# A change to a kernel

A Trainium2 kernel in Tile for eight cores. Each change is traced through the code before it is run; then its result is given, and at the end why.

## The inputs

From the reference program:

~~~python
kernel_name = 'mk_adj_resnorm_d1_adj_r2_240e25'
_drawn_inputs = setup_float32
def setup_float32(seed: int=0):
    np.random.seed(seed)
    _w = jnp.asarray
    def _rec_inputs():
        import jax
        import jax.numpy as jnp
        _gk = jax.random.key(0)
        x = -0.0002928 + 1 * jax.random.normal(jax.random.fold_in(_gk, 1), (3327, 512), jnp.float32)
        _w = (1.0 + jnp.arange(3327, dtype=jnp.float32)) ** (-0.5)
        _w = _w / _w.mean()
        _pij = jnp.clip(0.00120228 * _w[:, None] * _w[None, :], 0.0, 1.0)
        _a = jax.random.uniform(jax.random.fold_in(_gk, 2), (3327, 3327)) < _pij
        _af = _a.astype(jnp.float32)
        adj = _af
        return (x, adj)
    x, adj = _rec_inputs()
    def _L0_gnn_setup():
        import jax, jax.numpy as jnp
        import numpy as np
        import math
        SENT_DIM = 512
        N_SENT = 2048
        key = jax.random.key(0)
        ks = jax.random.split(key, 8)
        D = SENT_DIM
        s = 1.0 / math.sqrt(D)
        return {'sent_embed': jax.random.normal(ks[0], (N_SENT, D), dtype=jnp.float32), 'adj_tensor': jax.random.randint(ks[1], (N_SENT, N_SENT), 0, 2).astype(jnp.float32), 'W_q': jax.random.uniform(ks[2], (D, D), jnp.float32, -s, s), 'b_q': jax.random.uniform(ks[3], (D,), jnp.float32, -s, s), 'W_k': jax.random.uniform(ks[4], (D, D), jnp.float32, -s, s), 'b_k': jax.random.uniform(ks[5], (D,), jnp.float32, -s, s), 'W_v': jax.random.uniform(ks[6], (D, D), jnp.float32, -s, s), 'b_v': jax.random.uniform(ks[7], (D,), jnp.float32, -s, s)}
    _L0_gnn_all = _L0_gnn_setup()
    _L0_gnn_in = {k: v for k, v in _L0_gnn_all.items() if k in ('W_q', 'b_q', 'W_k', 'b_k', 'W_v', 'b_v')}
    del _L0_gnn_all
    return {'x': x, 'adj': adj, 'L0_gnn_W_q': _L0_gnn_in['W_q'], 'L0_gnn_b_q': _L0_gnn_in['b_q'], 'L0_gnn_W_k': _L0_gnn_in['W_k'], 'L0_gnn_b_k': _L0_gnn_in['b_k'], 'L0_gnn_W_v': _L0_gnn_in['W_v'], 'L0_gnn_b_v': _L0_gnn_in['b_v']}
def setup_float32(seed=0):
    import zlib
    import numpy as np
    out = dict(_drawn_inputs(seed))
    spreads = {}
    factors = {'L0_gnn_b_q': 28.826, 'L0_gnn_b_k': 64.0, 'L0_gnn_b_v': 3.276}
    for name, (base, spread) in spreads.items():
        noise = np.random.default_rng([zlib.crc32(name.encode()), seed]).standard_normal(out[name].shape)
        drawn = base * np.exp(spread * noise) if base else spread * noise
        out[name] = jnp.asarray(drawn.astype(out[name].dtype))
    for name, factor in factors.items():
        out[name] = (out[name] * factor).astype(out[name].dtype)
    return out
def setup_inputs():
    return {k: jnp.asarray(v).astype(jnp.bfloat16) for k, v in setup_float32(0).items()}
~~~

## The kernel

This version passes the check below.

~~~python
import math
from concourse import mybir
import concourse.bass as bass
from concourse.masks import make_identity
F = mybir.dt.float32
B = mybir.dt.bfloat16
A = mybir.AluOpType
AF = mybir.ActivationFunctionType
AX = mybir.AxisListType
N = 3327
D = 512
R = 416
NT = 26
SCALE = 1.0 / math.sqrt(D)
NEG = -10000.0
DEP = mybir.DependencyInfo(mybir.DependencyClass.Sync, mybir.DependencyReason.DATA)
LOW = -3.0e38
def input_shard_spec():
    return {}
def kernel(tc, ins, outs):
    nc = tc.nc
    x, adj, out = ins["x"], ins["adj"], outs[0]
    wq, bq = ins["L0_gnn_W_q"], ins["L0_gnn_b_q"]
    wk, bk = ins["L0_gnn_W_k"], ins["L0_gnn_b_k"]
    wv, bv = ins["L0_gnn_W_v"], ins["L0_gnn_b_v"]
    groups = [list(range(8))]
    PS = bass.MemoryType.PSUM
    with (
        tc.tile_pool(name="const", bufs=1) as cp,
        tc.tile_pool(name="work", bufs=2) as wp,
        tc.tile_pool(name="ps_s", bufs=2, space=PS) as ps_s,
        tc.tile_pool(name="ps_t", bufs=2, space=PS) as ps_t,
        tc.tile_pool(name="ps_a", bufs=1, space=PS) as ps_a,
        tc.tile_pool(name="ps_m", bufs=1, space=PS) as ps_m,
        tc.manual_schedule(engines={mybir.EngineType.PE}),
    ):
        ident = cp.tile([128, 128], B, name="ident")
        make_identity(nc, ident[:])
        warm = cp.tile([128, 512], B, name="warm")
        nc.vector.memset(warm[:], 0.0)
        identf = cp.tile([128, 128], F, name="identf")
        ef = cp.tile([128, 32], F, name="ef")
        eb = cp.tile([128, 32], B, name="eb")
        ef4 = cp.tile([128, 4, 32], F, name="ef4")
        ones_b = cp.tile([1, 128], B, name="ones_b")
        one_f = cp.tile([1, 1], F, name="one_f")
        halfneg = cp.tile([128, 1], F, name="halfneg")
        wqk = cp.tile([128, 8, D], B, name="wqk")
        wq_sb, wk_sb = wqk[:, 0:4, :], wqk[:, 4:8, :]
        wv_sb = cp.tile([128, 4, D], B, name="wv_sb")
        bq_sb = cp.tile([128, 4], B, name="bq_sb")
        bk_sb = cp.tile([128, 4], B, name="bk_sb")
        bv_sb = cp.tile([1, D], B, name="bv_sb")
        nc.scalar.dma_start(out=wq_sb, in_=wq.rearrange("(p c) d -> p c d", c=4))
        nc.scalar.dma_start(out=bq_sb[:], in_=bq.rearrange("(p c) -> p c", c=4))
        nc.scalar.dma_start(out=bk_sb[:], in_=bk.rearrange("(p c) -> p c", c=4))
        nc.scalar.dma_start(out=bv_sb[:], in_=bv.rearrange("(o d) -> o d", o=1))
        pid = nc.sync.partition_id()
        r0 = nc.sync.snap(pid * R)
        r3 = nc.s_assert_within(
            nc.sync.snap(r0 + 384 - pid // 7), 383, N - 32,
            skip_runtime_bounds_check_because="the core index is at most 7, and at 7 the row is 3295",
        )
        x_own = cp.tile([128, 3, D], B, name="x_own")
        x_own3 = cp.tile([32, D], B, name="x_own3")
        nc.sync.dma_start(
            out=x_own[:], in_=x[bass.ds(r0, 384), :].rearrange("(t p) d -> p t d", p=128)
        )
        nc.sync.dma_start(out=x_own3[:], in_=x[bass.ds(r3, 32), :])
        nc.sync.dma_start(out=wk_sb, in_=wk.rearrange("(p c) d -> p c d", c=4))
        adj_t = [cp.tile([128, 8 * R], B, name=f"adj{t}") for t in range(3)]
        adj3 = cp.tile([128, 2 * R], B, name="adj3")
        x_sb = cp.tile([128, NT, D], B, name="x_sb")
        x_rem = cp.tile([64, 4, D], B, name="x_rem")
        nc.sync.dma_start(out=adj_t[0][:, 0:N], in_=adj[bass.ds(r0, 128), :])
        pw = ps_m.tile([128, 512], F, name="misc")
        for k in range(10):
            nc.tensor.matmul(pw[:], lhsT=warm[:, 0:128], rhs=warm[:], start=True, stop=True)
        xoT = cp.tile([128, 4, R], B, name="xoT")
        for t in range(4):
            w = 128 if t < 3 else 32
            src = x_own[:, t, :] if t < 3 else x_own3[:]
            pt = ps_t.tile([128, 8, 128], B, name="pt")
            for c in range(4):
                nc.tensor.transpose(
                    pt[:, c, 0:w], src[:, c * 128 : (c + 1) * 128], ident[0:w, 0:w]
                )
            eng = nc.vector.tensor_copy if t % 2 == 0 else nc.scalar.copy
            eng(out=xoT[:, :, t * 128 : t * 128 + w], in_=pt[:, 0:4, 0:w])
        xA = cp.tile([128, 4, 8, 256], B, name="xA")
        xB = cp.tile([128, 4, 8, 160], B, name="xB")
        with tc.collective(replica_groups=groups, shared_outs=[xA[:], xB[:]], sems=2) as cc:
            i0 = cc.remote_dma_broadcast_einops(
                xA[:], xoT[:, :, 0:256], remote_sem=cc.sems[0], repeat="R p c i -> S p c R i"
            )
            i1 = cc.remote_dma_broadcast_einops(
                xB[:], xoT[:, :, 256:416], remote_sem=cc.sems[1], repeat="R p c i -> S p c R i"
            )
            cc.wait_inc(cc.sems[0], i0, acquire=[xA[:]])
            cc.wait_inc(cc.sems[1], i1, acquire=[xB[:]])
        xo3r = cp.tile([128, 4, 128], B, name="xo3r")
        for g in range(4):
            nc.gpsimd.tensor_copy(out=xo3r[:, :, 32 * g : 32 * g + 32], in_=xoT[:, :, 384:416])
        nc.vector.tensor_copy(out=identf[:], in_=ident[:])
        nc.vector.tensor_reduce(
            out=ef[:], in_=identf[:].rearrange("p (g i) -> p i g", g=4), axis=AX.X, op=A.add
        )
        nc.vector.tensor_copy(out=eb[:], in_=ef[:])
        nc.gpsimd.tensor_copy(out=ef4[:], in_=ef[:, None, :].to_broadcast([128, 4, 32]))
        nc.vector.memset(ones_b[:], 1.0)
        nc.vector.memset(one_f[:], 1.0)
        nc.vector.memset(halfneg[:], -0.5)
        m1 = cp.tile([128, 4, D], B, name="m1")
        for h in range(2):
            pm = ps_s.tile([128, 2, 512], F, name="s")
            for k in range(2):
                m = 2 * h + k
                for c in range(4):
                    nc.tensor.matmul(
                        pm[:, k, :],
                        lhsT=wq_sb[:, c, m * 128 : (m + 1) * 128],
                        rhs=wk_sb[:, c, :],
                        start=(c == 0),
                        stop=(c == 3),
                    )
            if h == 0:
                gate = nc.vector.tensor_copy(out=m1[:, 0:2, :], in_=pm[:])
            else:
                nc.vector.tensor_copy(out=m1[:, 2, :], in_=pm[:, 0, :])
                nc.scalar.copy(out=m1[:, 3, :], in_=pm[:, 1, :])
        def wt_b(pv, wt, bt):
            for m in range(4):
                for c in range(4):
                    nc.tensor.matmul(
                        pv[:, m : m + 1],
                        lhsT=wt[:, c, m * 128 : (m + 1) * 128],
                        rhs=bt[:, c : c + 1],
                        start=(c == 0),
                        stop=(c == 3),
                    )
        w_sb = cp.tile([128, 4], F, name="w_sb")
        pv = ps_m.tile([128, 512], F, name="misc")
        wt_b(pv, wk_sb, bq_sb)
        nc.vector.tensor_scalar_mul(out=w_sb[:], in0=pv[:, 0:4], scalar1=SCALE)
        qT = cp.tile([128, 4, R], B, name="qT")
        for h in range(2):
            pq = ps_s.tile([128, 2, 512], F, name="s")
            for c in range(4):
                for k in range(2):
                    m = 2 * h + k
                    nc.tensor.matmul(
                        pq[:, k, 0:R],
                        lhsT=m1[:, c, m * 128 : (m + 1) * 128],
                        rhs=xoT[:, c, :],
                        start=(c == 0),
                        stop=(c == 3),
                    )
            nc.scalar.activation(
                out=qT[:, 2 * h, :], in_=pq[:, 0, 0:R], func=AF.Identity,
                bias=w_sb[:, 2 * h : 2 * h + 1], scale=SCALE,
            )
            nc.vector.tensor_scalar(
                out=qT[:, 2 * h + 1, :], in0=pq[:, 1, 0:R], scalar1=SCALE,
                scalar2=w_sb[:, 2 * h + 1 : 2 * h + 2], op0=A.mult, op1=A.add,
            )
        u_sb = cp.tile([128, 4], B, name="u_sb")
        pu = ps_m.tile([128, 512], F, name="misc")
        wt_b(pu, wq_sb, bk_sb)
        nc.vector.tensor_copy(out=u_sb[:], in_=pu[:, 0:4])
        c_sb = cp.tile([128, 4], F, name="c_sb")
        pc = ps_m.tile([128, 512], F, name="misc")
        for t in range(4):
            for c in range(4):
                lhs = xoT[:, c, t * 128 : (t + 1) * 128] if t < 3 else xo3r[:, c, :]
                nc.tensor.matmul(
                    pc[:, t : t + 1], lhsT=lhs, rhs=u_sb[:, c : c + 1], start=(c == 0), stop=False
                )
            for c in range(4):
                nc.tensor.matmul(
                    pc[:, t : t + 1],
                    lhsT=bq_sb[:, c : c + 1].to_broadcast([128, 128]),
                    rhs=bk_sb[:, c : c + 1],
                    start=False,
                    stop=(c == 3),
                )
        nc.vector.tensor_scalar_mul(out=c_sb[:], in0=pc[:, 0:4], scalar1=SCALE)
        def late(**kw):
            d = nc.sync.dma_start(**kw)
            tc.add_manual_dep(d.ins, gate.ins.name, DEP, reason="the all-gather goes first")
        xr = x[0:2912, :].rearrange("(r i) d -> i r d", i=R)
        xA_sb = x_sb[:, 0:16, :].rearrange("p (r t) d -> p t r d", t=2)
        for t in range(2):
            late(out=xA_sb[:, t, 0:4, :], in_=xr[128 * t : 128 * t + 128, 0:4])
        late(out=adj_t[1][:, 0:N], in_=adj[bass.ds(r0 + 128, 128), :])
        for t in range(2):
            late(out=xA_sb[:, t, 4:7, :], in_=xr[128 * t : 128 * t + 128, 4:7])
        late(out=x_sb[:, 14:16, :], in_=x[2912:3168, :].rearrange("(t p) d -> p t d", p=128))
        late(out=x_sb[:, 16:23, :], in_=xr[256:384])
        late(out=x_sb[:, 23, :], in_=x[3168:3296, :])
        for r in range(8):
            n = 32 if r < 7 else 31
            rows = x[R * r + 384 : R * r + 384 + n, :]
            late(out=x_sb[32 * (r % 4) : 32 * (r % 4) + n, 24 + r // 4, :], in_=rows)
        late(out=adj_t[2][:, 0:N], in_=adj[bass.ds(r0 + 256, 128), :])
        late(out=wv_sb[:], in_=wv.rearrange("(c p) d -> p c d", p=128))
        for r in range(8):
            n = 32 if r < 7 else 31
            rows = x[R * r + 384 : R * r + 384 + n, :]
            late(out=x_rem[32 * (r % 2) : 32 * (r % 2) + n, r // 2, :], in_=rows)
        nc.vector.memset(adj3[96:128, 2 * R - 1 : 2 * R], 0.0)
        for g in range(4):
            n = 2 * R if g < 3 else 2 * R - 1
            late(
                out=adj3[32 * g : 32 * g + 32, 0:n],
                in_=adj[bass.ds(r3, 32), 2 * R * g : 2 * R * g + n],
            )
        xBr = cp.tile([128, 4, 8, 32], B, name="xBr")
        nc.scalar.copy(out=xBr[:, :, 0:7, :], in_=xB[:, :, 0:7, 128:160])
        nc.scalar.copy(out=xBr[:, :, 7, 0:31], in_=xB[:, :, 7, 129:160])
        nc.gpsimd.memset(xBr[:, :, 7, 31:32], 0.0)
        wvT = cp.tile([128, 4, D], B, name="wvT")
        def build_wvT():
            for e in range(4):
                pt = ps_t.tile([128, 8, 128], B, name="pt")
                for c in range(4):
                    nc.tensor.transpose(
                        pt[:, c, :], wv_sb[:, e, c * 128 : (c + 1) * 128], ident[:]
                    )
                nc.scalar.copy(out=wvT[:, :, e * 128 : (e + 1) * 128], in_=pt[:, 0:4, :])
        CH = [(0, 1024), (1024, 2048), (2048, 3072), (3072, N)]
        def columns(c, k, b):
            if k < 2:
                r = 4 * k + 2 * b
                return xA[:, c, r : r + 2, :].rearrange("p r i -> p (r i)"), 512
            if k == 2:
                return xB[:, c, 4 * b : 4 * b + 4, 0:128], 512
            return xBr[:, c, :, :].rearrange("p r i -> p (r i)")[:, 0:255], 255
        def adj_view(a, k):
            v = a[:].rearrange("p (r i) -> p r i", i=R)
            if k < 2:
                return v[:, 4 * k : 4 * k + 4, 0:256], 256
            if k == 2:
                return v[:, :, 256:384], 128
            return None, 32
        def masked_max(m, e, dst, n, acc):
            nc.vector.tensor_scalar(
                out=e[:, 0:n], in0=m[:, 0:n], scalar1=0.0, scalar2=NEG, op0=A.is_equal, op1=A.mult
            )
            nc.vector.tensor_tensor_reduce(
                out=dst, in0=m[:, 0:n], in1=e[:, 0:n], scale=1.0, scalar=LOW,
                op0=A.add, op1=A.max, accum_out=acc,
            )
        def S_chunk(t, k, tt, mx):
            lo, hi = CH[k]
            n = hi - lo
            sp = ps_s.tile([128, 2, 512], F, name="s")
            spf = sp[:].rearrange("p a b -> p (a b)")
            nb = 2 if k < 3 else 1
            for c in range(4):
                for b in range(nb):
                    rhs, w = columns(c, k, b)
                    nc.tensor.matmul(
                        sp[:, b, 0:w], lhsT=qT[:, c, t * 128 : (t + 1) * 128], rhs=rhs,
                        start=(c == 0), stop=(c == 3),
                    )
            m_sb = wp.tile([128, 1024], F, name="m_sb")
            e_sb = wp.tile([128, 1024], F, name="e_sb", bufs=1)
            a = adj_t[t][:].rearrange("p (r i) -> p r i", i=R)
            def p1(o, i0, i1):
                nc.vector.scalar_tensor_tensor(
                    out=o, in0=i0, scalar=c_sb[:, t : t + 1], in1=i1, op0=A.add, op1=A.mult
                )
            if k < 3:
                i1, w = adj_view(adj_t[t], k)
                p1(
                    m_sb[:, 0:n].rearrange("p (r i) -> p r i", i=w),
                    spf[:, 0:n].rearrange("p (r i) -> p r i", i=w), i1,
                )
            else:
                p1(
                    m_sb[:, 0:224].rearrange("p (r i) -> p r i", i=32),
                    spf[:, 0:224].rearrange("p (r i) -> p r i", i=32), a[:, 0:7, 384:416],
                )
                p1(m_sb[:, 224:255], spf[:, 224:255], a[:, 7, 384:415])
            masked_max(m_sb, e_sb, tt[:, lo:hi], n, mx[:, k : k + 1])
        def softmax_begin():
            return wp.tile([128, N], F, name="tt"), wp.tile([128, 4], F, name="mx")
        def exp_chunks(tt, P, ls, nm, ks):
            for k in ks:
                lo, hi = CH[k]
                nc.scalar.activation(
                    out=P[:, lo:hi], in_=tt[:, lo:hi], func=AF.Exp, bias=nm[:], scale=1.0,
                    accum_out=ls[:, k : k + 1],
                )
        def neg_max(mx):
            nm = wp.tile([128, 1], F, name="nm")
            nc.vector.tensor_reduce(out=nm[:], in_=mx, axis=AX.X, op=A.max, negate=True)
            return nm
        def softmax_end(tt, mx):
            nm = neg_max(mx[:])
            P = wp.tile([128, N], B, name="P")
            ls = wp.tile([128, 4], F, name="ls")
            exp_chunks(tt, P, ls, nm, range(4))
            l = wp.tile([128, 1], F, name="l")
            nc.vector.tensor_reduce(out=l[:], in_=ls[:], axis=AX.X, op=A.add)
            rl = wp.tile([128, 1], F, name="rl")
            nc.vector.reciprocal(out=rl[:], in_=l[:])
            return P, rl
        def T_chunk(P, pT, b):
            cnt = min(8, NT - b)
            pt = ps_t.tile([128, 8, 128], B, name="pt")
            for k in range(cnt):
                lo = (b + k) * 128
                hi = min(lo + 128, N)
                nc.tensor.transpose(pt[0 : hi - lo, k, :], P[:, lo:hi], ident[:])
            if cnt == 8:
                eng = nc.vector.tensor_copy if b == 0 else nc.scalar.copy
                eng(out=pT[:, b : b + 8, :], in_=pt[:])
            else:
                nc.scalar.copy(out=pT[:, b, :], in_=pt[:, 0, :])
                nc.scalar.copy(out=pT[0:127, b + 1, :], in_=pt[0:127, 1, :])
        def AX_chunk(ax, pT, b, first=0, last=NT - 1):
            for j in range(b, min(b + 8, NT)):
                k = 128 if j < NT - 1 else 127
                nc.tensor.matmul(
                    ax[:], lhsT=pT[0:k, j, :], rhs=x_sb[0:k, j, :], start=(j == first), stop=(j == last)
                )
        def finish(cc, t, y_ps, x_res, w):
            h = wp.tile([128, D], F, name="h", bufs=1)
            nc.vector.scalar_tensor_tensor(
                out=h[0:w], in0=y_ps[0:w], scalar=0.0, in1=x_res, op0=A.max, op1=A.add
            )
            st = wp.tile([128, 6], F, name="st")
            nc.vector.bn_stats(out=st[0:w], in_=h[0:w])
            mv = wp.tile([128, 2], F, name="mv")
            nc.vector.bn_aggr(out=mv[0:w], in_=st[0:w])
            rs = wp.tile([128, 1], F, name="rs")
            nc.vector.tensor_scalar_add(out=rs[0:w], in0=mv[0:w, 1:2], scalar1=1e-5)
            nc.gpsimd.tensor_tensor(out=rs[0:w], in0=rs[0:w], in1=halfneg[0:w], op=A.pow)
            o = wp.tile([w, D], B, name=f"o{w}", bufs=2 if w == 128 else 1)
            nc.vector.tensor_scalar(
                out=o[:], in0=h[0:w], scalar1=mv[0:w, 0:1], scalar2=rs[0:w], op0=A.subtract, op1=A.mult
            )
            rc, sem = rcs[t], cc.sems[t % 2]
            inc = cc.remote_dma_broadcast_einops(rc, o[:], remote_sem=sem, repeat="R p f -> S p R f")
            cc.wait_inc(sem, inc, acquire=[rc])
            lo = 128 * t
            nc.sync.dma_start(
                out=out[0:2912, :].rearrange("(r i) d -> i r d", i=R)[lo : lo + w], in_=rc[:, 0:7, :]
            )
            if t < 3:
                nc.sync.dma_start(out=out[2912 + lo : 2912 + lo + w, :], in_=rc[:, 7, :])
            else:
                nc.sync.dma_start(out=out[N - 31 : N, :], in_=rc[1:32, 7, :])
        def project_T(axn, w):
            aT = wp.tile([128, 4, 128], B, name="aT")
            if w == 128:
                pab = ps_t.tile([128, 8, 128], B, name="pt")
                for c in range(4):
                    nc.tensor.transpose(pab[:, c, :], axn[:, c * 128 : (c + 1) * 128], ident[:])
                nc.scalar.copy(out=aT[:], in_=pab[:, 0:4, :])
            else:
                pa = ps_m.tile([128, 512], F, name="misc")
                for c in range(4):
                    nc.tensor.matmul(
                        pa[:, c * 32 : (c + 1) * 32], lhsT=axn[:, c * 128 : (c + 1) * 128], rhs=eb[:],
                        start=True, stop=True,
                    )
                nc.vector.tensor_copy(
                    out=aT[:, :, 0:w], in_=pa[:, 0:128].rearrange("p (c i) -> p c i", c=4)
                )
            return aT
        def project_y(cc, t, aT):
            w = 128 if t < 3 else 32
            y = ps_m.tile([128, 512], F, name="misc")
            nc.tensor.matmul(y[0:w], lhsT=ones_b[:, 0:w], rhs=bv_sb[:], start=True, stop=False)
            for c in range(4):
                nc.tensor.matmul(y[0:w], lhsT=aT[:, c, 0:w], rhs=wvT[:, c, :], start=False, stop=(c == 3))
            finish(cc, t, y, x_own[:, t, :] if t < 3 else x_own3[:], w)
        def AX_end(ax, rl):
            axn = wp.tile([128, D], B, name="axn")
            nc.scalar.activation(out=axn[:], in_=ax[:], func=AF.Copy, scale=rl[:])
            return axn
        def S_small():
            sp = ps_s.tile([128, 2, 512], F, name="s")
            for c in range(4):
                for b in range(3):
                    for g in range(4):
                        if b == 0:
                            rhs = xA[:, c, 2 * g : 2 * g + 2, :].rearrange("p r i -> p (r i)")
                            dst = sp[32 * g : 32 * g + 32, 0, :]
                        elif b == 1:
                            rhs = xB[:, c, 2 * g : 2 * g + 2, 0:128]
                            dst = sp[32 * g : 32 * g + 32, 1, 0:256]
                        else:
                            rhs = xBr[:, c, 2 * g : 2 * g + 2, :].rearrange("p r i -> p (r i)")
                            dst = sp[32 * g : 32 * g + 32, 1, 256:320]
                        nc.tensor.matmul(
                            dst, lhsT=qT[:, c, 384:416], rhs=rhs, start=(c == 0 and b < 2),
                            stop=(c == 3), tile_position=(0, 32 * g), skip_group_check=(b > 0),
                        )
            spf = sp[:].rearrange("p a b -> p (a b)")
            tt = wp.tile([128, N], F, name="tt")
            mx = wp.tile([128, 4], F, name="mx")
            m_sb = wp.tile([128, 1024], F, name="m_sb")
            e_sb = wp.tile([128, 1024], F, name="e_sb", bufs=1)
            a3 = adj3[:].rearrange("p (r i) -> p r i", i=R)
            n = 2 * R
            for lo, w, i0 in ((0, 256, 0), (512, 128, 256), (768, 32, 384)):
                nc.vector.scalar_tensor_tensor(
                    out=m_sb[:, lo : lo + 2 * w].rearrange("p (r i) -> p r i", i=w),
                    in0=spf[:, lo : lo + 2 * w].rearrange("p (r i) -> p r i", i=w),
                    scalar=c_sb[:, 3:4], in1=a3[:, :, i0 : i0 + w], op0=A.add, op1=A.mult,
                )
            nc.vector.memset(m_sb[96:128, n - 1 : n], LOW)
            masked_max(m_sb, e_sb, tt[:, 0:n], n, mx[:, 0:1])
            return tt, mx
        def S_small_end(tt, mx):
            n = 2 * R
            pmx = ps_m.tile([128, 512], F, name="misc")
            nc.tensor.transpose(pmx[0:1, 0:128], mx[:, 0:1], identf[:])
            m32 = wp.tile([1, 32], F, name="m32")
            nc.vector.tensor_reduce(
                out=m32[:], in_=pmx[0:1, 0:128].rearrange("p (g i) -> p i g", g=4), axis=AX.X, op=A.max,
                negate=True,
            )
            m128 = wp.tile([1, 4, 32], F, name="m128")
            nc.vector.tensor_copy(out=m128[:], in_=m32[:, None, :].to_broadcast([1, 4, 32]))
            pm2 = ps_m.tile([128, 512], F, name="misc")
            nc.tensor.matmul(
                pm2[:, 0:1], lhsT=m128[:].rearrange("p a b -> p (a b)"), rhs=one_f[:], start=True, stop=True
            )
            nm = wp.tile([128, 1], F, name="nm")
            nc.vector.tensor_copy(out=nm[:], in_=pm2[:, 0:1])
            P = wp.tile([128, N], B, name="P")
            ls = wp.tile([128, 4], F, name="ls")
            nc.scalar.activation(
                out=P[:, 0:n], in_=tt[:, 0:n], func=AF.Exp, bias=nm[:], scale=1.0, accum_out=ls[:, 0:1]
            )
            pl = ps_m.tile([128, 512], F, name="misc")
            nc.tensor.matmul(
                pl[:, 0:1], lhsT=ef4[:].rearrange("p a b -> p (a b)"), rhs=ls[:, 0:1], start=True, stop=True
            )
            rl = wp.tile([128, 1], F, name="rl")
            nc.vector.reciprocal(out=rl[:], in_=pl[:, 0:1])
            return P, rl
        def T_small(P):
            pt = ps_t.tile([128, 8, 128], B, name="pt")
            for k in range(6):
                nc.tensor.transpose(pt[:, k, :], P[:, k * 128 : (k + 1) * 128], ident[:])
            nc.tensor.transpose(pt[0:64, 6, :], P[:, 768:832], ident[:])
            pT = wp.tile([128, NT, 128], B, name="pT")
            nc.vector.tensor_copy(out=pT[:, 0:6, :], in_=pt[:, 0:6, :])
            nc.vector.tensor_copy(out=pT[0:64, 6, :], in_=pt[0:64, 6, :])
            return pT
        def AX_small(ax, pT, ks):
            for k in ks:
                for g in range(4):
                    if k < 4:
                        kk, rhs = 128, x_sb[:, 2 * (2 * g + k // 2) + k % 2, :]
                    elif k < 6:
                        kk, rhs = 128, x_sb[:, 16 + 2 * g + k - 4, :]
                    else:
                        kk = 64 if g < 3 else 63
                        rhs = x_rem[0:kk, g, :]
                    nc.tensor.matmul(
                        ax[32 * g : 32 * g + 32, :], lhsT=pT[0:kk, k, 32 * g : 32 * g + 32], rhs=rhs,
                        start=(k == 0), stop=(k == 6), tile_position=(0, 32 * g),
                    )
        def new_pT():
            return wp.tile([128, NT, 128], B, name="pT")
        def new_ax():
            return ps_a.tile([128, 512], F, name="ax")
        rc1 = cp.tile([128, 8, D], B, name="rc1")
        rc2 = cp.tile([128, 8, D], B, name="rc2")
        rcs = [wqk[:], rc1[:], rc2[:], wqk[0:32]]
        tt, mx = softmax_begin()
        P = wp.tile([128, N], B, name="P")
        ls = wp.tile([128, 4], F, name="ls")
        S_chunk(0, 0, tt, mx)
        S_chunk(0, 1, tt, mx)
        nm0 = neg_max(mx[:, 0:2])
        exp_chunks(tt, P, ls, nm0, (0, 1))
        S_chunk(0, 2, tt, mx)
        S_chunk(0, 3, tt, mx)
        nm = neg_max(mx[:])
        exp_chunks(tt, P, ls, nm, (2, 3))
        corr = wp.tile([128, 1], F, name="corr")
        nc.scalar.activation(out=corr[:], in_=nm0[:], func=AF.Exp, bias=nm[:], scale=-1.0)
        pT, ax = new_pT(), new_ax()
        nxt = softmax_begin()
        S_chunk(1, 0, *nxt)
        T_chunk(P, pT, 0)
        T_chunk(P, pT, 8)
        S_chunk(1, 1, *nxt)
        AX_chunk(ax, pT, 0, 0, 15)
        S_chunk(1, 2, *nxt)
        AX_chunk(ax, pT, 8, 0, 15)
        ax_a = wp.tile([128, D], F, name="h", bufs=1)
        nc.scalar.copy(out=ax_a[:], in_=ax[:])
        S_chunk(1, 3, *nxt)
        P1, rl1 = softmax_end(*nxt)
        nxt = softmax_begin()
        S_chunk(2, 0, *nxt)
        ax = new_ax()
        T_chunk(P, pT, 16)
        T_chunk(P, pT, 24)
        S_chunk(2, 1, *nxt)
        AX_chunk(ax, pT, 16, 16)
        AX_chunk(ax, pT, 24, 16)
        l = wp.tile([128, 1], F, name="l")
        l2 = wp.tile([128, 2], F, name="l2")
        nc.vector.tensor_reduce(
            out=l2[:], in_=ls[:].rearrange("p (a b) -> p a b", b=2), axis=AX.X, op=A.add
        )
        nc.vector.scalar_tensor_tensor(
            out=l[:], in0=l2[:, 0:1], scalar=corr[:], in1=l2[:, 1:2], op0=A.mult, op1=A.add
        )
        rl = wp.tile([128, 1], F, name="rl")
        nc.vector.reciprocal(out=rl[:], in_=l[:])
        nc.vector.scalar_tensor_tensor(
            out=ax_a[:], in0=ax_a[:], scalar=corr[:], in1=ax[:], op0=A.mult, op1=A.add
        )
        axn = wp.tile([128, D], B, name="axn")
        nc.scalar.activation(out=axn[:], in_=ax_a[:], func=AF.Copy, scale=rl[:])
        P, rl = P1, rl1
        with tc.collective(replica_groups=groups, shared_outs=[wqk[:], rc1[:]], sems=2) as cc:
            pT, ax = new_pT(), new_ax()
            T_chunk(P, pT, 0)
            T_chunk(P, pT, 8)
            S_chunk(2, 2, *nxt)
            build_wvT()
            AX_chunk(ax, pT, 0)
            aT = project_T(axn, 128)
            S_chunk(2, 3, *nxt)
            P2, rl2 = softmax_end(*nxt)
            T_chunk(P, pT, 16)
            AX_chunk(ax, pT, 8)
            project_y(cc, 0, aT)
            nxt = S_small()
            T_chunk(P, pT, 24)
            AX_chunk(ax, pT, 16)
            AX_chunk(ax, pT, 24)
            axn = AX_end(ax, rl)
            P, rl = P2, rl2
            pT, ax = new_pT(), new_ax()
            T_chunk(P, pT, 0)
            T_chunk(P, pT, 8)
            aT = project_T(axn, 128)
            AX_chunk(ax, pT, 0)
            project_y(cc, 1, aT)
        with tc.collective(replica_groups=groups, shared_outs=[rc2[:], wqk[0:32]], sems=2) as cc:
            T_chunk(P, pT, 16)
            AX_chunk(ax, pT, 8)
            P3, rl3 = S_small_end(*nxt)
            T_chunk(P, pT, 24)
            AX_chunk(ax, pT, 16)
            AX_chunk(ax, pT, 24)
            axn = AX_end(ax, rl)
            pT3, ax3 = T_small(P3), new_ax()
            aT = project_T(axn, 128)
            AX_small(ax3, pT3, range(0, 3))
            project_y(cc, 2, aT)
            AX_small(ax3, pT3, range(3, 7))
            axn = AX_end(ax3, rl3)
            project_y(cc, 3, project_T(axn, 32))
~~~

## The check

Each version is built for the chip and then run in the instruction-level simulator with its race detector on. The run must end, and the outputs must be finite and agree with the reference within bounds. A version can fail by a data race, a semaphore race, a deadlock, NaN or inf, wrong values, a read of memory that it has not written, or a refusal by the build. The simulator fills memory that was never written with NaN and refuses most reads of bytes that still belong to an earlier tile. Tile gives a tile its slot at its first write; tiles of one tag take their slots in the order in which the code first writes them, while other ready work may be reordered; a deadlock over slots is found when the kernel is built.

## Change 1, to the kernel above

~~~diff
--- before.py
+++ after.py
@@ -32,7 +32,7 @@
         tc.tile_pool(name="ps_t", bufs=2, space=PS) as ps_t,
         tc.tile_pool(name="ps_a", bufs=1, space=PS) as ps_a,
         tc.tile_pool(name="ps_m", bufs=1, space=PS) as ps_m,
-        tc.manual_schedule(engines={mybir.EngineType.PE}),
+        tc.manual_schedule(engines={mybir.EngineType.PE, mybir.EngineType.Pool}),
     ):
         ident = cp.tile([128, 128], B, name="ident")
         make_identity(nc, ident[:])
@@ -341,7 +341,7 @@
             nc.vector.tensor_scalar(
                 out=o[:], in0=h[0:w], scalar1=mv[0:w, 0:1], scalar2=rs[0:w], op0=A.subtract, op1=A.mult
             )
-            rc, sem = rcs[t], cc.sems[t % 2]
+            rc, sem = rcs[t], cc.sems[t]
             inc = cc.remote_dma_broadcast_einops(rc, o[:], remote_sem=sem, repeat="R p f -> S p R f")
             cc.wait_inc(sem, inc, acquire=[rc])
             lo = 128 * t
@@ -473,7 +473,8 @@
             return ps_a.tile([128, 512], F, name="ax")
         rc1 = cp.tile([128, 8, D], B, name="rc1")
         rc2 = cp.tile([128, 8, D], B, name="rc2")
-        rcs = [wqk[:], rc1[:], rc2[:], wqk[0:32]]
+        rc3 = xA[0:32, 0:2].rearrange("p c r i -> p (c r i)").rearrange("p (r f) -> p r f", f=D)
+        rcs = [wqk[:], rc1[:], rc2[:], rc3]
         tt, mx = softmax_begin()
         P = wp.tile([128, N], B, name="P")
         ls = wp.tile([128, 4], F, name="ls")
@@ -524,7 +525,7 @@
         axn = wp.tile([128, D], B, name="axn")
         nc.scalar.activation(out=axn[:], in_=ax_a[:], func=AF.Copy, scale=rl[:])
         P, rl = P1, rl1
-        with tc.collective(replica_groups=groups, shared_outs=[wqk[:], rc1[:]], sems=2) as cc:
+        with tc.collective(replica_groups=groups, shared_outs=rcs, sems=4) as cc:
             pT, ax = new_pT(), new_ax()
             T_chunk(P, pT, 0)
             T_chunk(P, pT, 8)
@@ -549,7 +550,6 @@
             aT = project_T(axn, 128)
             AX_chunk(ax, pT, 0)
             project_y(cc, 1, aT)
-        with tc.collective(replica_groups=groups, shared_outs=[rc2[:], wqk[0:32]], sems=2) as cc:
             T_chunk(P, pT, 16)
             AX_chunk(ax, pT, 8)
             P3, rl3 = S_small_end(*nxt)
~~~

### Trace

1. The hunks in order.
- `manual_schedule` gains `EngineType.Pool`, so Pool, like PE, keeps the written order.
- `finish` uses `cc.sems[t]` in place of `cc.sems[t % 2]`.
- `rc3` is a view of `xA[0:32, 0:2]` and replaces `wqk[0:32]` as receive buffer 3.
- The first output collective takes `shared_outs=rcs, sems=4`.
- The second collective's `with` is removed, so tiles 2 and 3 run inside the first.

2. Pool order: can an in-order Pool wait on something that needs a later Pool instruction? The written order is identity, the `xA` and `xB` broadcasts, waits 0 and 1, four `xo3r` copies, `ef4`, the `xBr` memset, then the `finish` sequences. The broadcasts need `xoT`, which comes from PE transposes and vector/scalar copies that need only `ident` from Pool. After the waits, `xo3r` needs `xoT`, and `ef4` needs `ef` from Vector. In `finish`, `rs` is produced by Vector before the `pow`, and `o` follows the `pow`. Every edge points backwards in the text, and the eight cores run one program. No cycle is formed through Pool.

3. Semaphores: t=0,1,2,3 select `sems[0]` to `sems[3]`, and `sems=4` supplies four. Each gets one broadcast's `inc` and one `cc.wait_inc(sem, inc, ...)`. No two broadcasts share a count, so an increment for t=2 cannot meet the wait for t=0. This closes on `rc, sem = rcs[t], cc.sems[t]`.

4. Shape of `rc3`: `xA` is [128,4,8,256]. The slice is [32,2,8,256], with 2·8·256 = 4096 contiguous elements, split as r=8, f=512. The source for t=3 is `o` with w=32, [32,512]. The reads `rc[:, 0:7, :]` and `rc[1:32, 7, :]` stay inside the view. Partitions 0 to 31 come from dim 0, and later dims step within the row, as the Trainium skill's SBUF page requires. Legal, with no new SBUF bytes.

5. `xA` readers: who still reads it when the merged collective opens? `S_chunk(2, 0)` and `S_chunk(2, 1)` precede the `with`. `S_chunk(2, 2)` uses `xB`, and `S_chunk(2, 3)` uses `xBr`. `S_small()` is inside the `with` and reads `xA[:, c, 2 * g : 2 * g + 2, :]` for c=0..3, which covers partitions 0:32 and c=0,1, the bytes of `rc3`. Readiness given at entry therefore cannot by itself protect those reads. Can a fast peer's t=3 write land before a slow core's `S_small`?

6. Follow a peer Q and a slow core S. Q's t=3 broadcast is written after its waits for t=0, 1 and 2. If broadcast and wait both sit on Pool, the first hunk fixes that order. The wait for t=1 needs S's t=1 contribution. That contribution reads `o`, which needs `y` from `project_y(cc, 1, aT)`, and this is behind `S_small()` in S's manual PE order. The Trainium skill's TensorE page states that matmuls start and complete in program order, so `y` being complete means the `S_small` matmuls had finished reading. The chain is S's `S_small`, S's `y`, S's `o`, S's send, Q's wait on `sems[1]`, Q's t=3 send. It is closed for every peer, and the wait on `sems[2]` repeats it. The printed code does not show which engine carries `wait_inc` and the broadcast trigger; the closure rests on Pool.

7. Local side: `cc.wait_inc(sem, inc, acquire=[rc3])` follows `S_small` and takes over the same bytes, so Tile sees a dependency from the PE reads. The final output DMAs follow the acquire. Whether the builder objects to a read of a shared output between entry and acquire is not shown.

8. `rc2` and `wqk`: `rc2` has no earlier user. `wqk` was last read by the `m1`, `wt_b(pv, wk_sb, ...)` and `wt_b(pu, wq_sb, ...)` matmuls, all long before the `with`. Tile 3 no longer overwrites `wqk` while the t=0 output DMA may read it. Each buffer is written once in the collective.

9. Slots: three `o128` tiles now live in one collective with two slots. The t=2 tile needs t=0's slot, whose reader is the t=0 broadcast. That send needs nothing from t=2, so a release on its completion makes progress. A release held until the `with` exits would stall, but no printed line says so. `o32` has its own slot. The `ps_t`, `ps_a` and `ps_m` orders are unchanged, because PE order is unchanged.

10. Removed block: the second entry's handshake covered `rc2` and `wqk[0:32]`. `rc2` is now offered at the first entry, and `rc3` is protected by the chain of step 6. Nothing else waited on it.

11. Weighing: no certain fault emerges. The riskiest access is the t=3 remote write into `xA` against `S_small`, closed by `cc.wait_inc(sem, inc, acquire=[rc])` for t=1 on an in-order Pool. The residue is a data race if that wait is elsewhere, or a build deadlock over `o128`. A pass is expected.

Verdict before the run: it passes the check (chance of passing: 66 in 100).

### Result

The version failed with a data race.

~~~text
concourse.bass_interp.WorkerRaceCondition: Worker process crashed during simulation: 3 (exit code 1), 4 (exit code 1), 5 (exit code 1), 6 (exit code 1), 7 (exit code 1), 8 (exit code 1)
Worker 3 raised bass_rust.RaceCondition: Multi-core race on xA_187: prior op issued by core 2, current op issued by core 4 (detected on core 2)
WRITE(xA_187) without proper synchronization with prior op READ(xA_187) which is core 2 PE instruction #672, but this WRITE is only synchronized with core 2 PE instructions through #464.
Prior Instruction I-755 :  PE Matmult out=[dt.float32@s_742_set:[[1024, 32], [1, 512]]] in=[dt.bfloat16@xA_187_set+2048:[[8192, 128], [1, 512]], dt.bfloat16@qT_249_set+800:[[1664, 128], [1, 32]]] start_tensor_calc=False stop_tensor_calc=False tile_size=(128, 32) tile_position=(0, 0) ldweights=False  layer=timed_kernel
Current Instruction I-1022 :  PL RemoteDMABroadcastHostgenTriggerAnt wait:S[DVE_88]>=104 out=[dt.bfloat16@xA_187_set:[[8192, 32], [1, 4096]]] in=[dt.bfloat16@o32_1020_set:[[512, 32], [1, 512]]] contiguous_bytes=1024 remote_sem=106 remote_sem_name=collective_5_88 local_sem_update=SyncUpdate(sync_type='semaphore', id=122, ant_name='DMAHOSTGEN3_88', update_mode='sem-add-imm', update_value=16, update_reg=None) src_stride_d=0 src_stride_i=262144 src_stride_j=0 dst_stride_s=1024 dst_stride_i=262144 dst_stride_j=0 dim_i=32 dim_j=1 dst_shared=False cce=0 cce_dtype=0 replica_group_size=8 port_peer_only [cut]
Prior Instruction Traceback:
File "kernel.py", line 541, in kernel
nxt = S_small()
File "kernel.py", line 398, in S_small
nc.tensor.matmul(
Current Instruction Traceback:
File "kernel.py", line 566, in kernel
project_y(cc, 3, project_T(axn, 32))
~~~

## Trying a fix

Core 4's tile 3 broadcast (I-1022) writes `rc3`, that is `xA[0:32, 0:2]`, on core 2, while core 2's `S_small` matmul I-755, PE #672, may still read it. Entry readiness covers core 2's PE only through #464, and `S_small` runs inside the `with`. Making `rc3` a view of `xA` set this off. Step 6 closed the chain through the tile 1 wait, but `cc.wait_inc` executes nothing by default: it holds local users of `acquire`, not the tile 3 send. A repair can hold every tile 3 send until all cores' tile 1 sends have arrived. Each of those follows `y`, whose matmuls follow `S_small` on PE. `block_collective=True` at t=1 supplies that and keeps the merged collective. `wqk`, `rc1` and `rc2` have no readers of old data inside the block.

~~~diff
--- before.py
+++ after.py
@@ -344,5 +344,5 @@
             rc, sem = rcs[t], cc.sems[t]
             inc = cc.remote_dma_broadcast_einops(rc, o[:], remote_sem=sem, repeat="R p f -> S p R f")
-            cc.wait_inc(sem, inc, acquire=[rc])
+            cc.wait_inc(sem, inc, acquire=[rc], block_collective=(t == 1))
             lo = 128 * t
             nc.sync.dma_start(
~~~

The tile 1 wait becomes a Pool wait that precedes the tile 2 and tile 3 sends, so a tile 3 write is ordered after every peer's `S_small`. Each core sends tile 1 before it waits, so no cycle among cores appears. The slot of tile 2's `o` depends only on the tile 0 send. The remaining risk is a hidden slot or semaphore fault behind the first race; it looks smaller than the chance of a clean run. Chance of passing: 84 in 100.

The patched version passed the check.

The passing run confirms that a blocking wait at t=1 closes the race; the patched version was not run on a chip. The patch cures the fault and keeps the merged collective and `rc3`. It orders slightly more than the race needs: the Pool wait also holds the tile 2 send, whose target `rc2` needs no such order. Blocking at t=2 instead would hold, of the sends, only the tile 3 send (not run).

## Why change 1 failed

A default `cc.wait_inc` orders this core's later accesses to `acquire=`. A send that uses nothing from an acquired buffer can be held by the collective's entry, by data that the send depends on, or by an earlier wait of its own core with `block_collective=True`. Before the change no output broadcast wrote `xA`: tile 3 went into `wqk[0:32]`, offered by a second entry that stood after `S_small()`. The fault takes both hunks, the view of `xA` and the removal of that entry: an entry there would have offered the view only after these reads.

On a chip, likely only the checker objects: core 4 still has its work up to tile 3 to do, and an overwrite would need core 2 to lag behind that; no such run is shown (not run), and nothing in the code forbids it.

The trace in hindsight. Step 6 went wrong at "Q's t=3 broadcast is written after its waits for t=0, 1 and 2": written after is not held by. It admitted that the engine carrying the wait was not printed, yet called the chain closed. Its PE half holds, and the patched version rests on it: tile 1's `y` comes after the `S_small` matmuls.

Step 5 had the deciding fact: entry readiness cannot cover reads made inside the `with`. Step 2 counted "waits 0 and 1" as Pool instructions, which by default they are not. Step 7's acquire orders only local accesses. Steps 10 and 11 repeat the open chain, though step 11 named a data race as the residue.

Step 8 implied that the old `wqk[0:32]` could be overwritten under the t=0 output DMA; the second entry offered it again only after the local reads written before that entry, that DMA's among them. Step 9's stall over `o128` did not appear: the patched version keeps the two slots and builds.

To carry over. When a live buffer becomes a remote receive buffer, check that its last local read stands before the collective entry that offers it, or that every peer's send is ordered after that read, by a blocking wait or by data that the send depends on. A default `cc.wait_inc` on another buffer does not by itself delay a later send of the same collective that uses nothing from that buffer.
